# A change to a kernel

A Trainium2 kernel in raw Bass. Each change is traced through the code before it is run; then its result is given, and at the end why.

## The inputs

From the reference program:

~~~python
kernel_name = 'mk_adj_preln_d2_adj_r2_659172'
_drawn_inputs = setup_inputs
def setup_inputs(seed: int=0):
    np.random.seed(seed)
    _w = jnp.asarray
    def _rec_inputs():
        import jax
        import jax.numpy as jnp
        _gk = jax.random.key(seed)
        x = -0.0005207 + 1.001 * jax.random.normal(jax.random.fold_in(_gk, 1), (8192, 128), jnp.float32)
        _a = jax.random.bernoulli(jax.random.fold_in(_gk, 2), 0.00195312, (8192, 8192))
        _a = jnp.logical_or(_a, jnp.swapaxes(_a, -1, -2))
        _a = jnp.logical_or(_a, jnp.eye(8192, dtype=bool))
        _af = _a.astype(jnp.float32)
        adj = _af
        return (x, adj)
    x, adj = _rec_inputs()
    def _L0_gnn_setup():
        import jax, jax.numpy as jnp
        import numpy as np
        N = 4096
        D = 128
        ALPHA = 0.2
        NEG_INF = -9000000000000000.0
        key = jax.random.key(seed)
        k1, k2, k3, k4, k5, k6 = jax.random.split(key, 6)
        inputs = jax.random.normal(k1, (N, D), dtype=jnp.float32)
        adj = (jax.random.uniform(k2, (N, N)) < 32.0 / N).astype(jnp.float32)
        adj = jnp.maximum(adj, jnp.eye(N, dtype=jnp.float32))
        cmt_weight = jax.random.uniform(k3, (N, 1), dtype=jnp.float32)
        W = jax.random.normal(k4, (D, D), dtype=jnp.float32) * (1.0 / np.sqrt(D))
        a1 = jax.random.normal(k5, (D, 1), dtype=jnp.float32) * 0.1
        a2 = jax.random.normal(k6, (D, 1), dtype=jnp.float32) * 0.1
        return {'inputs': inputs, 'adj': adj, 'cmt_weight': cmt_weight, 'W': W, 'a1': a1, 'a2': a2}
    _L0_gnn_all = _L0_gnn_setup()
    _L0_gnn_in = {k: v for k, v in _L0_gnn_all.items() if k in ('cmt_weight', 'W', 'a1', 'a2')}
    del _L0_gnn_all
    def _L1_gnn_setup():
        import jax, jax.numpy as jnp
        import numpy as np
        N = 10000
        D = 128
        F = 128
        K = F // 8
        key = jax.random.key(seed)
        k1, k2, k3, k4, k5 = jax.random.split(key, 5)
        h = jax.random.normal(k1, (N, D), dtype=jnp.float32)
        adj = jax.random.uniform(k2, (N, N), dtype=jnp.float32)
        W1 = jax.random.normal(k3, (D, K), dtype=jnp.float32) * 0.05
        W2 = jax.random.normal(k4, (K, D, F), dtype=jnp.float32) * 0.05
        b = jax.random.normal(k5, (K, F), dtype=jnp.float32) * 0.05
        return {'h': h, 'adj': adj, 'W1': W1, 'W2': W2, 'b': b}
    _L1_gnn_all = _L1_gnn_setup()
    _L1_gnn_in = {k: v for k, v in _L1_gnn_all.items() if k in ('W1', 'W2', 'b')}
    del _L1_gnn_all
    return {'x': x, 'adj': adj, 'L0_gnn_cmt_weight': _L0_gnn_in['cmt_weight'], 'L0_gnn_W': _L0_gnn_in['W'], 'L0_gnn_a1': _L0_gnn_in['a1'], 'L0_gnn_a2': _L0_gnn_in['a2'], 'L1_gnn_W1': _L1_gnn_in['W1'], 'L1_gnn_W2': _L1_gnn_in['W2'], 'L1_gnn_b': _L1_gnn_in['b']}
def setup_inputs(seed=0):
    import zlib
    import numpy as np
    out = dict(_drawn_inputs(seed))
    spreads = {}
    factors = {'L0_gnn_a1': 6.427, 'L1_gnn_b': 6.357}
    for name, (base, spread) in spreads.items():
        noise = np.random.default_rng([zlib.crc32(name.encode()), seed]).standard_normal(out[name].shape)
        drawn = base * np.exp(spread * noise) if base else spread * noise
        out[name] = jnp.asarray(drawn.astype(out[name].dtype))
    for name, factor in factors.items():
        out[name] = (out[name] * factor).astype(out[name].dtype)
    return out
~~~

## The kernel

This version passes the check below. Parts that the changes do not touch are left out, as marked.

~~~python
from contextlib import ExitStack
import concourse.bass as bass
from concourse import mybir
FP32 = mybir.dt.float32
BF16 = mybir.dt.bfloat16
FP32R = mybir.dt.float32r
U8 = mybir.dt.uint8
U16 = mybir.dt.uint16
ALU = mybir.AluOpType
ACT = mybir.ActivationFunctionType
AX = mybir.AxisListType
EPS = 1e-5
SLOPE = 0.2
EDGE = 64.0
def build(nc, x, adj, W, a1, a2, W1, W2, b, out):
    N, D = x.shape
    K = W1.shape[1]
    P = 128
    T = 8
    BLK = P * T
    NB = N // BLK
    NT = NB * T
    C = T // 2
    HB = 512
    IT = NB // 2
    HT = T // 2
# ... lines 27 to 30 left out
    zrow_d = nc.dram_tensor("zrow_d", [NT, P], FP32).ap()
    maskT_d = nc.dram_tensor("maskT_d", [NB, NB, P, C * BLK], U16).ap()
    msg_d = nc.dram_tensor("msg_d", [P, NT, 2 * D], FP32R).ap()
    keep_d = nc.dram_tensor("keep_d", [P, NT, 2 * D], FP32).ap()
    credit_d = nc.dram_tensor("credit_d", [1, P], FP32).ap()
    ctx = ExitStack()
    with ctx:
        def sb(name, shape, dt=FP32):
            return ctx.enter_context(nc.sbuf_tensor(name, shape, dt))
        def bank(name):
            return ctx.enter_context(nc.psum_tensor(name, [P, HB], FP32))
        def sem(name):
            return ctx.enter_context(nc.semaphore(name))
        adj_sb = sb("adj_sb", [P, 4, HT * BLK])
# ... lines 45 to 47 left out
        msgs = nc.alloc_sbuf_tensor_at("msgs", [P, NT, 2, D], FP32R, offset=msgs_at)
        mask32 = sb("mask32", [P, 2, 2, BLK], FP32R)
# ... lines 50 to 52 left out
        ut = sb("ut", [P, T, D + 1])
# ... lines 54 to 64 left out
        keep = sb("keep", [P, 2, 2 * D])
        msg = sb("msg", [P, 2, 2 * D], FP32R)
        msg32 = sb("msg32", [P, D])
# ... lines 68 to 106 left out
        masks = adj_sb[:, :, :].rearrange("p s n -> p (s n)").bitcast(U8)\
# ... lines 108 to 114 left out
        ot_ps = [bank("ot_ps0"), bank("ot_ps1"), bank("ot_ps2")]
# ... lines 116 to 121 left out
        ROW = D + 1
        GROUPS = [(0, 3), (3, 6), (6, 8)]
        NODE = h_ps[:, D:D + K]
        BIAS = h_ps[:, D + K:D + K + D]
# ... lines 126 to 146 left out
        turned = sem("turned")
        evicted = sem("evicted")
        mt_stored = [sem("mt_stored0"), sem("mt_stored1")]
        p_ready = sem("p_ready")
        p_used = [sem(f"p_used{r}") for r in range(4)]
        ot_copied = sem("ot_copied")
        den_step = sem("den_step")
        den_read = sem("den_read")
        xt_in = sem("xt_in")
        u_read = sem("u_read")
        x1_step = sem("x1_step")
        mv_done = sem("mv_done")
        std_done = sem("std_done")
        rstd_done = sem("rstd_done")
        xn_done = sem("xn_done")
# ... lines 162 to 164 left out
        node_copied = sem("node_copied")
        hw_done = sem("hw_done")
        hw_scaled = [sem("hw_scaled0"), sem("hw_scaled1")]
        fold_step = sem("fold_step")
        prod_read = sem("prod_read")
        cut_step = sem("cut_step")
        kept = sem("kept")
        msg_out = [sem("msg_out0"), sem("msg_out1")]
        keep_out = [sem("keep_out0"), sem("keep_out1")]
        msgs_in = [sem(f"msgs_in{s}") for s in range(NB)]
        masks_in = [sem(f"masks_in{q}") for q in range(4)]
        keeps_in = sem("keeps_in")
        conv_dve = sem("conv_dve")
        conv_act = sem("conv_act")
        conv_used = [[sem(f"conv_used{r}{h}") for h in range(2)] for r in range(2)]
# ... lines 180 to 190 left out
        PERIOD = 7
        def on_dve(first, t, ib):
            return ib == 0 or (first and t < T * PERIOD and t % PERIOD in (1, 4))
        def dve_count(first, t, ib):
            return sum(on_dve(first, v, h) for v in range(NT) for h in range(2) if (v, h) <= (t, ib))
        def act_count(first, t, ib):
            return sum(not on_dve(first, v, h) for v in range(NT) for h in range(2) if (v, h) <= (t, ib))
        first_dve = dve_count(True, NT, 0)
        first_act = act_count(True, NT, 0)
        def ends_block(jg):
            return isinstance(jg, int) and jg == IT - 1
        def attention_loop(eng, turn, start_block=None, end_block=None, alone=False):
            def one_block(ib, finish, last):
                if start_block:
                    start_block(ib, last)
                if alone or not finish:
                    turn(ib * IT, ib, 0, finish, False)
                with eng.Fori(1 if alone or not finish else 0, IT - 1) as jg:
                    turn(ib * IT + jg, ib, jg, finish, False)
                turn(ib * IT + IT - 1, ib, IT - 1, finish, last)
                if end_block:
                    end_block(ib)
            one_block(0, False, False)
            with eng.Fori(0, NB - 2) as before:
                one_block(before + 1, True, False)
            one_block(NB - 1, True, True)
        @block.sync
        def _(sp):
            for i in range(NB):
                sp.dma_start(wh[:, i * T:(i + 1) * T, :], x_v[i]).then_inc(x_in, 16)
            sp.dma_start(w_sb[:, :], W).then_inc(par_in, 16)
            sp.dma_start(a12[:, 0:1], a1).then_inc(par_in, 16)
            sp.dma_start(a12[:, 1:2], a2).then_inc(par_in, 16)
            sp.dma_start(b_sb[:, :], b).then_inc(par_in, 16)
            sp.dma_start(wcat[:, K * D:K * D + K], W1).then_inc(par_in, 16)
            sp.dma_start(wcat[:, 0:K * D].rearrange("c (k f) -> c k f", f=D),
                         W2.rearrange("k c f -> c k f")).then_inc(w2_in, 16)
            def turn(i, ib, jg, finish, last):
                for p in range(2):
                    for h in range(2):
                        q = 2 * p + h
                        sp.wait_ge(adj_cast[q], i)
                        sp.dma_start(adj_sb[:, q, :].rearrange("p (t n) -> p t n", n=BLK),
                                     adj_v[bass.ds(ib, 1), :, h * HT:(h + 1) * HT,
                                           bass.ds((2 * jg + p) * BLK, BLK)].rearrange("i p t n -> (i p) t n"))\
                          .then_inc(adj_in[q], 16)
            attention_loop(sp, turn)
            for q in range(4):
                sp.wait_ge(adj_cast[q], NB * IT)
            for p in range(2):
                sp.wait_ge(mt_stored[p], 16 * 2 * IT)
            def load_messages(s):
                sp.dma_start(msgs[:, s * T:(s + 1) * T, :, :].rearrange("p n c f -> p (n c f)").bitcast(FP32),
                             msg_d[:, s * T:(s + 1) * T, :].rearrange("p n f -> p (n f)").bitcast(FP32))\
                  .then_inc(msgs_in[s], 16)
            def load_masks(ii, s):
                q = s % 4
                if isinstance(ii, int) and s >= 4:
                    sp.wait_ge(conv_dve, dve_count(True, (s - 3) * T - 1, 1))
                    sp.wait_ge(conv_act, act_count(True, (s - 3) * T - 1, 1))
                elif not isinstance(ii, int):
                    sp.wait_ge(conv_dve, first_dve + (ii - 1) * NT + (s - 3) * T)
                    sp.sem_inc(past_sp, 1)
                    sp.wait_ge(conv_act, first_act + (ii - 1) * NT + (s - 3) * T)
                    sp.sem_inc(past_sp, 1)
                sp.dma_start(masks_w[:, q, :, :],
                             maskT_d[s, bass.ds(2 * ii, 2), :, :].rearrange("i p w -> p i w"))\
                  .then_inc(masks_in[q], 16)
            def load_kept(ii):
                sp.wait_ge(out_ready, ii * 4 + 4)
                sp.dma_start(keeps[:, :, :], keep_d[:, bass.ds(2 * T * ii, 2 * T), :]).then_inc(keeps_in, 16)
            for s in range(4):
                load_masks(0, s)
            sp.wait_ge(turned, C * NB * NB)
            for p in range(2):
                sp.wait_ge(mt_stored[p], 16 * NB * IT)
            for r in range(4):
                sp.wait_ge(p_used[r], 4 * NB * IT)
            for s in range(NB):
                sp.wait_ge(kept, (s + 1) * T + 2)
                load_messages(s)
                if s >= 4:
                    load_masks(0, s)
            load_kept(0)
            with sp.Fori(0, NB // 2 - 1) as before:
                for s in range(NB):
                    load_masks(before + 1, s)
                load_kept(before + 1)
        @block.gpsimd
        def _(pool):
            pool.sem_inc(prod_read, 1)
            pool.sem_inc(kept, 1)
            pool.memset(ident[:, :], 0.0).then_inc(consts, 1)
            pool.memset(ident16[:, :], 0.0).then_inc(consts, 1)
# ... lines 285 to 292 left out
            for stored in (msg_out[1], keep_out[1]):
                pool.dma_start(credit_d, ones[0:1, :]).then_inc(stored, 16)
                pool.wait_ge(stored, 16)
            def confirm(p, count):
                pool.wait_ge(msg_out[p], 16 * count)
                pool.wait_ge(keep_out[p], 16 * count)
                pool.sem_inc(kept, 1)
            def finish_tile(p, u, m):
                confirm(1 - p, u + 1)
                for g in range(2):
                    pool.wait_ge(hw_scaled[g], 2 * m + 3)
                for r, n in enumerate((8, 4, 2)):
                    if r:
                        pool.wait_ge(fold_step, 3 * m + r)
                    pool.tensor_tensor(prod[:, 0:n, :], prod[:, 0:n, :], prod[:, n:2 * n, :], ALU.add)\
                        .then_inc(fold_step, 1)
                pool.wait_ge(fold_step, 3 * m + 3)
                pool.tensor_tensor(msg32[:, :], prod[:, 0, :], prod[:, 1, :], ALU.add).then_inc(prod_read, 1)
                high, low = msg[:, p, 0:D], msg[:, p, D:2 * D]
                pool.wait_ge(prod_read, m + 2)
                pool.sem_inc(past_pool, 1)
                pool.tensor_copy(high, msg32[:, :]).then_inc(cut_step, 1)
                pool.wait_ge(cut_step, 2 * m + 1)
                pool.tensor_tensor(low, msg32[:, :], high.bitcast(FP32), ALU.subtract).then_inc(cut_step, 1)
                pool.wait_ge(cut_step, 2 * m + 2)
                pool.sem_inc(past_pool, 1)
                pool.dma_start(msg_d[:, bass.ds(m, 1), :].bitcast(FP32), msg[:, p:p + 1, :].bitcast(FP32))\
                    .then_inc(msg_out[p], 16)
                pool.wait_ge(node_copied, 2 * m + 3)
                pool.wait_ge(xn_done, m + 1)
                pool.sem_inc(past_pool, 1)
                pool.dma_start(keep_d[:, bass.ds(m, 1), :], keep[:, p:p + 1, :]).then_inc(keep_out[p], 16)
            def load_z(ib):
                pool.dma_start(zbf[:, bass.ds((ib % 2) * BLK, BLK)],
                               zrow_d[bass.ds(ib * T, T), :].rearrange("t p -> (t p)").partition_broadcast(P))\
                    .then_inc(zb_in, 16)
            pool.wait_ge(z_stored, 16)
            load_z(0)
            def start_block(ib, last):
                if not last:
                    pool.wait_ge(zb_in, 16 * (ib + 1))
                    pool.wait_ge(p_ready, T * NB * ib)
                    load_z(ib + 1)
            def finish_block(ib):
                with pool.Fori(0, IT) as jg:
                    for p in range(2):
                        u = ib * IT + jg
                        finish_tile(p, u, 2 * u + p)
            start_block(0, False)
            with pool.Fori(0, NB - 2) as before:
                start_block(before + 1, False)
                finish_block(before)
            finish_block(NB - 2)
            finish_block(NB - 1)
            confirm(1, IT * NB + 1)
        @block.scalar
        def _(act):
            act.sem_inc(node_copied, 1)
            act.sem_inc(hw_scaled[0], 1)
            act.sem_inc(hw_scaled[1], 1)
            act.wait_ge(setup_pe, 2)
            act.activation(tr_sb[:, :], u_ps[:, 0:D], ACT.Copy).then_inc(setup_act, 1)
            act.activation(w1T, u_ps[0:K, D:2 * D], ACT.Copy).then_inc(setup_act, 1)
            act.wait_ge(setup_pe, 4)
            act.activation(wa[:, :], h_ps[:, 0:2], ACT.Copy).then_inc(setup_act, 1)
            act.activation(wcat[:, K * D + K:], h_ps[:, D:2 * D], ACT.Copy).then_inc(setup_act, 1)
            act.wait_ge(consts, 7)
            act.sem_inc(out_stored, 32)
            act.wait_ge(mv8_done, 1)
            act.activation(std8, mv8[:, :, 1], ACT.Sqrt, bias=eps[:, :]).then_inc(std8_done, 1)
            def project(i):
                for g in range(2):
                    act.wait_ge(xnT_done, 2 * i + g + 1)
                    act.wait_ge(wh_done, 2 * i)
                    act.activation(hT4[:, g, :], mt_ps[g][:, :], ACT.Relu,
                                   accum_out=hsum[:, bass.ds(2 * i + g, 1)]).then_inc(hT_done, 1)
                for g in range(2):
                    act.wait_ge(wh_done, 2 * i + g + 1)
                    act.activation(wh[:, bass.ds(T * i + 4 * g, 4), :],
                                   ot_ps[g][:, :].rearrange("p (t f) -> p t f", f=D), ACT.Copy).then_inc(wh_copied, 1)
            project(0)
            with act.Fori(1, NB) as i:
                project(i)
            def cast(q, part, count, turned_before):
                act.wait_ge(adj_in[q], 16 * count)
                act.wait_ge(turned, turned_before)
                t = q % 2 * HT + part * (HT // 2)
                ins = act.activation(m8[:, q // 2, t:t + HT // 2, :].rearrange("p t n -> p (t n)"),
                                     adj_sb[:, q, part * (HT // 2) * BLK:(part + 1) * (HT // 2) * BLK], ACT.Copy,
                                     scale=EDGE)
                if part == 1:
                    ins.then_inc(adj_cast[q], 1)
            def evict(chunk, k, p, use):
                act.wait_ge(turned, chunk + 1)
                if k == 0 and not (isinstance(use, int) and use == 0):
                    act.wait_ge(p_ready, T * (2 * use + p - 1))
                    act.wait_ge(mt_stored[p], 16 * use)
                act.activation(mt[:, p, k, :], mt_ps[k % 2][:, :].bitcast(U16), ACT.Copy).then_inc(evicted, 1)
            for q in range(4):
                for part in range(2 if q < 3 else 1):
# ... lines 393 to 399 left out
            act.wait_ge(setup_pe, 8)
            act.activation(whsum[:, :], u_ps[:, 0:D], ACT.Copy).then_inc(setup_act, 1)
            act.activation(zT[:, :], u_ps[0:NT, D:D + P], ACT.Copy).then_inc(setup_act, 1)
            act.wait_ge(setup_act, 9)
            act.dma_start(zrow_d, zT[:, :]).then_inc(z_stored, 16)
            evict(0, 0, 0, 0)
            evict(1, 1, 0, 0)
            def relu_h(m):
                act.wait_ge(hps_done, m + 2)
                act.activation(hT[:, :], h_ps[:, 0:D], ACT.Relu).then_inc(h_done, 1)
            def finish_tile(k, p, u, m, t, pb, cast_ahead=None, relu_done=False):
                if k == 1:
                    act.wait_ge(mv_done, m + 2)
                    act.activation(std[:, :], mv[:, 1:2], ACT.Sqrt, bias=eps[:, :]).then_inc(std_done, 1)
                if k == 2:
                    if cast_ahead:
                        cast_ahead()
                if k == 2:
                    if not relu_done:
                        relu_h(m)
                    act.wait_ge(node_done, m + 1)
                    act.activation(node[:, :], NODE, ACT.Copy).then_inc(node_copied, 1)
                    act.wait_ge(kept, m + 1)
                    act.activation(keep[:, p, D:2 * D], BIAS, ACT.Copy).then_inc(node_copied, 1)
                    act.wait_ge(node_copied, 2 * m + 3)
                    act.wait_ge(prod_read, m + 1)
                if k >= 2:
                    for g in ((0, 1) if k == 2 else (2, 3)):
                        act.wait_ge(hw_done, 4 * m + g + 1)
                        for j in range(4):
                            head = 4 * g + j
                            ins = act.activation(prod[:, head, :], hw_ps[g % 2][:, j * D:(j + 1) * D], ACT.Copy,
                                                 scale=node[:, head:head + 1])
                        ins.then_inc(hw_scaled[g % 2], 1)
            def load_xt(pb):
                act.wait_ge(mv_done, T * pb + 1)
                act.dma_start(xt[:, :, :], x_v[bass.ds(pb, 1)].rearrange("i p t f -> (i p) t f")).then_inc(xt_in, 16)
            def start_block(ib, last):
                if not (isinstance(ib, int) and ib == 0):
                    load_xt(ib - 1)
            def turn(i, ib, jg, finish, last):
                for p in range(2):
                    n = 2 * i + p
                    for k in range(C):
                        if k < 2:
                            evict(C * n + k + 2, k + 2, p, 0)
                        elif not (last and p == 1):
                            evict(C * n + k + 2, k - 2, 1 - p, i + p)
                        if k == 2:
                            act.wait_ge(evicted, C * n + C)
                            act.dma_start(maskT_d[bass.ds(2 * jg + p, 1), bass.ds(ib, 1), :, :]
                                          .rearrange("s i p w -> (s i p) w"),
                                          mt[:, p, :, :].rearrange("p c n -> p (c n)")).then_inc(mt_stored[p], 16)
                        ahead = None if last else lambda: cast(2 * p, 1, i + 2, C * n + C)
                        if finish:
                            u = i - IT
                            finish_tile(k, p, u, 2 * u + p, 2 * jg + p, ib - 1, ahead)
                        elif k == 2 and ahead:
                            ahead()
                        if k == 0:
                            if not (last and p == 1):
                                cast(3 if p == 0 else 1, 1, i + 1 + p, C * n)
                        if k == 1 and not last:
                            cast(2 * p, 0, i + 2, C * n + C)
                        if k == 2 and not last:
                            cast(2 * p + 1, 0, i + 2, C * n + C)
            def end_block(ib):
                act.wait_ge(p_used[3], 4 * IT * (ib + 1))
                if not (isinstance(ib, int) and ib == 0):
                    act.wait_ge(u_read, T * ib)
                    act.wait_ge(den_read, ib)
                for h, (t0, t1) in enumerate(GROUPS):
                    act.activation(ut[:, t0:t1, :].rearrange("p t f -> p (t f)"),
                                   ot_ps[h][:, 0:(t1 - t0) * ROW], ACT.Copy).then_inc(ot_copied, 1)
            attention_loop(act, turn, start_block, end_block)
            load_xt(NB - 1)
            def convert(ii, first, t):
                s, r = t // T, t % 2
                for ib in range(2):
                    if not on_dve(first, t, ib):
                        act.wait_ge(masks_in[s % 4], 16 * (ii * (NB // 4) + s // 4 + 1))
                        if not (first and t < 2):
                            act.wait_ge(conv_used[r][ib], ii * (NT // 2) + t // 2)
                        act.activation(mask32[:, r, ib, :], masks[:, s % 4, ib, t % T // 2, :, t % 2], ACT.Copy)\
                           .then_inc(conv_act, 1)
            def take_bank(ii, ib):
                act.wait_ge(conv_used[1][ib], (ii + 1) * (NT // 2))
                act.wait_ge(y_turned, 4 * ii + 4)
                act.activation(yT[:, 2 * ib * HB:(2 * ib + 1) * HB], acc_ps[2 * ib][:, :], ACT.Copy, scale=1.0 / EDGE)\
                   .then_inc(y_act, 1)
            def store_out(ii, h):
                act.wait_ge(out_ready, 4 * ii + 2 * h + 6)
                act.dma_start(out_v[bass.ds(2 * ii + h, 1)].rearrange("i p t f -> (i p) t f"),
                              outs[:, h * T:(h + 1) * T, :]).then_inc(out_stored, 16)
            for t in range(NT):
                mi, at = t // PERIOD, t % PERIOD
                if mi < T:
                    m = (NB - 1) * T + mi
                    u, p = (NB - 1) * IT + mi // 2, mi % 2
                    if at == 0:
                        finish_tile(1, p, u, m, mi, NB - 1)
                    elif at == 3:
                        relu_h(m)
                    elif at == 4:
                        finish_tile(2, p, u, m, mi, NB - 1, None, True)
                    elif at == 6:
                        finish_tile(3, p, u, m, mi, NB - 1)
                convert(0, True, t)
            act.wait_ge(prod_read, NT + 1)
            with act.Fori(1, NB // 2) as ii:
                for t in range(NT):
                    convert(ii, False, t)
                    if t == 0:
                        take_bank(ii - 1, 0)
# ... lines 514 to 522 left out
        def _(pe):
# ... lines 524 to 529 left out
            pe.wait_ge(setup_act, 2)
            pe.matmul(h_ps[:, 0:2], tr_sb[:, :], a12[:, :], start=True, stop=True).then_inc(setup_pe, 1)
            pe.matmul(h_ps[:, D:2 * D], w1T, b_sb[:, :], start=True, stop=True).then_inc(setup_pe, 1)
            pe.wait_ge(setup_act, 4)
            def project(i):
                pe.wait_ge(xn8_done, i + 1)
                pe.wait_ge(hT_done, 2 * i)
                for g in range(2):
                    for j in range(4):
                        ins = pe.transpose(mt_ps[g][:, j * D:(j + 1) * D], xn8[:, 4 * g + j, :], ident[:, :])
                    ins.then_inc(xnT_done, 1)
                for g in range(2):
                    pe.wait_ge(hT_done, 2 * i + g + 1)
                    pe.wait_ge(wh_copied, 2 * i)
                    for j in range(4):
                        rows = hT4[:, g, j * P:(j + 1) * P]
                        pe.matmul(ot_ps[g][:, j * D:(j + 1) * D], rows, w_sb[:, :], start=True, stop=True)
                        ins = pe.matmul(hw_ps[0][:, bass.ds(2 * T * i + 8 * g + 2 * j, 2)], rows, wa[:, :],
                                        start=True, stop=True)
                    ins.then_inc(wh_done, 1)
            project(0)
            with pe.Fori(1, NB) as i:
# ... lines 552 to 557 left out
            pe.wait_ge(setup_dve, 13)
            pe.matmul(u_ps[:, 0:D], hrep[:, :], w_sb[:, :], start=True, stop=True).then_inc(setup_pe, 1)
            pe.wait_ge(setup_act, 7)
            pe.transpose(u_ps[0:NT, D:D + P], zcol[:, :], ident[:, :]).then_inc(setup_pe, 1)
            def turn_mask(chunk, k, p, casts):
                if k == 0:
                    for h in range(2):
                        pe.wait_ge(adj_cast[2 * p + h], casts)
                if not (isinstance(chunk, int) and chunk < 2):
                    pe.wait_ge(evicted, chunk - 1)
                words = mt_ps[k % 2][:, :].bitcast(BF16)
                for t in range(T):
                    ins = pe.transpose(words[:, t * P:(t + 1) * P],
                                       m8[:, p, t, :].bitcast(BF16)[:, k:BLK // 2:C], ident16[:, :])
                ins.then_inc(turned, 1)
            turn_mask(0, 0, 0, 1)
            turn_mask(1, 1, 0, 1)
            def finish_tile(k, m, pb):
                if k == 2:
                    pe.wait_ge(h_done, m + 1)
                    pe.matmul(h_ps[:, D:D + K + D], hT[:, :], wcat[:, K * D:], start=True, stop=True)\
                      .then_inc(node_done, 1)
                if k >= 2:
                    for g in ((0, 1) if k == 2 else (2, 3)):
                        pe.wait_ge(hw_scaled[g % 2], 2 * m + g // 2 + 1)
                        pe.matmul(hw_ps[g % 2][:, :], hT[:, :], wcat[:, g * HB:(g + 1) * HB], start=True, stop=True)\
                          .then_inc(hw_done, 1)
            def finish_turn_h(m):
                pe.wait_ge(xn_done, m + 1)
                pe.wait_ge(node_copied, 2 * m + 1)
                pe.transpose(h_ps[:, 0:D], xn[:, :], ident[:, :]).then_inc(hps_done, 1)
            pe.wait_ge(w2_in, 16)
            pe.wait_ge(setup_act, 9)
            pe.wait_ge(wh_scaled, NB + 1)
            def start_block(ib, last):
                if not (isinstance(ib, int) and ib == 0):
                    pe.wait_ge(ot_copied, 3 * ib)
                for h in range(3):
                    pe.matmul(ot_ps[h][:, :], zeros16[:, :], zeros16[:, :].unsqueeze(1).to_broadcast([P, 4, P]), start=True, stop=False)
            def turn(i, ib, jg, finish, last):
                for p in range(2):
                    n = 2 * i + p
                    m = 2 * (i - IT) + p
                    for k in range(C):
                        if k < 2:
                            turn_mask(C * n + k + 2, k + 2, p, 0)
                        elif not (last and p == 1):
                            turn_mask(C * n + k + 2, k - 2, 1 - p, i + 1 + p)
                        for b_ in range(2):
                            r = 2 * (k % 2) + b_
                            pe.wait_ge(p_ready, 2 * (C * n + k) + b_ + 1)
                            end = ends_block(jg) and p == 1 and k == C - 1 and b_ == 1
                            rows = whx[:, bass.ds((2 * jg + p) * T + 2 * k + b_, 1), :].rearrange("p t f -> p (t f)")
                            for h, (t0, t1) in enumerate(GROUPS):
                                for t in range(t0, t1):
                                    ins = pe.matmul(ot_ps[h][:, (t - t0) * ROW:(t - t0 + 1) * ROW],
                                                    p_sb[:, r, t * P:(t + 1) * P], rows, start=False, stop=end and t == t1 - 1)
                            ins.then_inc(p_used[r], 1)
                            if finish and k == 2 and b_ == 0:
                                finish_turn_h(m)
                        if finish:
                            finish_tile(k, m, ib - 1)
            attention_loop(pe, turn, start_block)
            def turn_result(ii):
                pe.wait_ge(y_act, 2 * ii + 2)
                pe.wait_ge(y_dve, 2 * ii + 2)
                pe.wait_ge(out_ready, 4 * ii + 4)
                for g in range(4):
                    for j in range(4):
                        ins = pe.transpose(y_ps[g][:, j * P:(j + 1) * P],
                                           yT[:, (4 * g + j) * P:(4 * g + j + 1) * P], ident[:, :])
                    ins.then_inc(y_turned, 1)
            def gather(ii, first):
                for t in range(NT):
                    s, r = t // T, t % 2
                    if t % T == 0:
                        pe.wait_ge(msgs_in[s], 16)
                    for ib in range(2):
                        if t == 0 and not first:
                            pe.wait_ge(y_act, 2 * (ii - 1) + ib + 1)
                            pe.wait_ge(y_dve, 2 * (ii - 1) + ib + 1)
                        if first and on_dve(first, t, ib):
                            pe.wait_ge(conv_dve, dve_count(True, t, ib))
                        elif first:
                            pe.wait_ge(conv_act, act_count(True, t, ib))
                        elif on_dve(first, t, ib):
                            pe.wait_ge(conv_dve, first_dve + (ii - 1) * NT + t + 1)
                        else:
                            pe.wait_ge(conv_act, first_act + (ii - 1) * NT + t + 1)
                        pe.sem_inc(past_pe, 1)
                        for c in range(2):
                            for h in range(2):
                                ins = pe.matmul(acc_ps[2 * ib + h][:, :], msgs[:, t, c, :],
                                                mask32[:, r, ib, h * HB:(h + 1) * HB],
                                                start=t == 0 and c == 0, stop=t == NT - 1 and c == 1)
                        ins.then_inc(conv_used[r][ib], 1)
                    mi, at = t // PERIOD, t % PERIOD
                    if first and mi < T:
                        m = (NB - 1) * T + mi
                        if at == 1:
                            finish_turn_h(m)
                        elif at == 2:
                            finish_tile(2, m, NB - 1)
                        elif at == 4:
                            finish_tile(3, m, NB - 1)
                    if t == 1 and not first:
                        turn_result(ii - 1)
            pe.wait_ge(ot_copied, 3 * NB)
            pe.wait_ge(evicted, C * NB * NB)
            gather(0, True)
# ... lines 668 to 671 left out
        def _(dve):
# ... lines 673 to 675 left out
            with dve.Fori(0, NB) as i:
                for t in range(T):
                    ins = dve.bn_stats(stat8[:, bass.ds(T * i + t, 1), :].rearrange("p t s -> p (t s)"),
                                       wh[:, bass.ds(T * i + t, 1), :].rearrange("p t f -> p (t f)"))
                ins.then_inc(stats8, 1)
            dve.wait_ge(stats8, NB)
            for n in range(NT):
# ... lines 683 to 687 left out
            def norm(i):
                dve.wait_ge(xnT_done, 2 * i)
                for t in range(T):
                    ins = dve.tensor_scalar(xn8[:, t, :], wh[:, bass.ds(T * i + t, 1), :]
                                            .rearrange("p t f -> p (t f)"),
                                            mv8[:, bass.ds(T * i + t, 1), 0:1].rearrange("p t s -> p (t s)"),
                                            rstd8[:, bass.ds(T * i + t, 1)], ALU.subtract, ALU.mult)
                ins.then_inc(xn8_done, 1)
# ... lines 696 to 728 left out
            def finish_tile(k, p, u, m, t, pb):
                x1 = keep[:, p, 0:D]
                if k == 0:
                    dve.wait_ge(den_read, pb + 1)
                    dve.scalar_tensor_tensor(att[:, :], whsum[:, :], empty[:, bass.ds(t, 1)],
                                             ut[:, bass.ds(t, 1), 0:D].rearrange("p t f -> p (t f)"),
                                             ALU.mult, ALU.add).then_inc(u_read, 1)
                elif k == 1:
                    dve.wait_ge(u_read, m + 1)
                    dve.tensor_scalar(att[:, :], att[:, :], rden[:, bass.ds(t, 1)], 0.0, ALU.mult, ALU.max)\
                       .then_inc(x1_step, 1)
                    dve.wait_ge(x1_step, 3 * m + 1)
                    dve.wait_ge(xt_in, 16 * (pb + 1))
                    dve.wait_ge(kept, m + 1)
                    dve.tensor_tensor(x1, att[:, :], xt[:, bass.ds(t, 1), :].rearrange("p t f -> p (t f)"), ALU.add)\
                       .then_inc(x1_step, 1)
                    dve.wait_ge(x1_step, 3 * m + 2)
                    dve.bn_stats(stat[:, :], x1).then_inc(x1_step, 1)
                    dve.wait_ge(x1_step, 3 * m + 3)
                    dve.sem_inc(past_dve, 1)
                    dve.bn_aggr(mv[:, :], stat[:, :]).then_inc(mv_done, 1)
                elif k == 2:
                    dve.wait_ge(std_done, m + 1)
                    dve.reciprocal(rstd[:, :], std[:, :]).then_inc(rstd_done, 1)
                    dve.wait_ge(rstd_done, m + 1)
                    dve.wait_ge(hps_done, m + 1)
                    dve.tensor_scalar(xn[:, :], x1, mv[:, 0:1], rstd[:, :], ALU.subtract, ALU.mult)\
                       .then_inc(xn_done, 1)
            def weigh(n, i, ib, p, k, b_, tile):
                r = 2 * (k % 2) + b_
                dve.wait_ge(p_used[r], 4 * i + 2 * p + k // 2)
                dve.scalar_tensor_tensor(p_sb[:, r, :], zbf[:, bass.ds((ib % 2) * BLK, BLK)],
                                         qcol[:, bass.ds(tile + b_, 1)], mtb[:, p, k, :, b_],
                                         ALU.max, ALU.mult).then_inc(p_ready, 1)
            def turn(i, ib, jg, finish, last):
                for p in range(2):
                    n = 2 * i + p
                    u = i - IT
                    for k in range(C):
                        c = C * n + k
                        tile = (2 * jg + p) * T + 2 * k
                        dve.wait_ge(evicted, c + 1)
                        weighed = p == 0 and k == 0 and isinstance(jg, int) and jg == 0
                        if not weighed:
                            weigh(n, i, ib, p, k, 0, tile)
                        if finish and k < 3:
                            finish_tile(k, p, u, 2 * u + p, 2 * jg + p, ib - 1)
                        if not weighed:
                            weigh(n, i, ib, p, k, 1, tile)
            def start_weights(ib):
                dve.wait_ge(zb_in, 16 * (ib + 1))
                dve.wait_ge(evicted, C * NB * ib + 1)
                for b_ in range(2):
                    weigh(NB * ib, IT * ib, ib, 0, 0, b_, 0)
            def end_block(ib):
                if not (isinstance(ib, int) and ib == NB - 1):
                    start_weights(ib + 1)
                dve.wait_ge(ot_copied, 3 * ib + 3)
                dve.tensor_scalar(empty[:, :], ut[:, :, D], 0.0, None, ALU.is_equal).then_inc(den_step, 1)
                dve.wait_ge(den_step, 2 * ib + 1)
                dve.scalar_tensor_tensor(den[:, :], empty[:, :], float(N), ut[:, :, D], ALU.mult, ALU.add)\
                   .then_inc(den_step, 1)
                dve.wait_ge(den_step, 2 * ib + 2)
                dve.reciprocal(rden[:, :], den[:, :]).then_inc(den_read, 1)
            start_weights(0)
            attention_loop(dve, turn, None, end_block, alone=True)
            def convert(ii, first, t):
                s, r = t // T, t % 2
                for ib in range(2):
                    if on_dve(first, t, ib):
                        dve.wait_ge(masks_in[s % 4], 16 * (ii * (NB // 4) + s // 4 + 1))
                        if not (first and t < 2):
                            dve.wait_ge(conv_used[r][ib], ii * (NT // 2) + t // 2)
                        dve.tensor_copy(mask32[:, r, ib, :], masks[:, s % 4, ib, t % T // 2, :, t % 2])\
                           .then_inc(conv_dve, 1)
            def take_bank(ii, ib):
                h = 2 * ib + 1
                dve.wait_ge(conv_used[1][ib], (ii + 1) * (NT // 2))
                dve.wait_ge(y_turned, 4 * ii + 4)
                dve.tensor_scalar(yT[:, h * HB:(h + 1) * HB], acc_ps[h][:, :], 1.0 / EDGE, None, ALU.mult)\
                   .then_inc(y_dve, 1)
            def add_rows(ii, g):
                rows = outs[:, 4 * g:4 * g + 4, :]
                if g == 0:
                    dve.wait_ge(keeps_in, 16 * (ii + 1))
                    dve.wait_ge(out_stored, 32 * ii + 32)
                dve.wait_ge(y_turned, 4 * ii + g + 5)
                dve.tensor_tensor(rows, y_ps[g][:, :].rearrange("p (n f) -> p n f", f=D),
                                  keeps[:, 4 * g:4 * g + 4, D:2 * D], ALU.add).then_inc(y_step, 1)
                dve.wait_ge(y_step, 4 * ii + g + 1)
                dve.scalar_tensor_tensor(rows, rows, 0.0, keeps[:, 4 * g:4 * g + 4, 0:D], ALU.max, ALU.add)\
                   .then_inc(out_ready, 1)
            def finish_last(mi, steps):
                for k in steps:
                    finish_tile(k, mi % 2, (NB - 1) * IT + mi // 2, (NB - 1) * T + mi, mi, NB - 1)
            finish_last(0, (0, 1))
            for t in range(NT):
                mi, at = t // PERIOD, t % PERIOD
                if at == 1 and mi < T:
                    finish_last(mi, (2,))
                elif at == PERIOD - 1 and mi + 1 < T:
                    finish_last(mi + 1, (0, 1))
                convert(0, True, t)
            dve.wait_ge(prod_read, NT + 1)
            with dve.Fori(1, NB // 2) as ii:
                for t in range(NT):
                    convert(ii, False, t)
                    if t == 0:
                        take_bank(ii - 1, 0)
# ... lines 838 to 844 left out
_INS = ["x", "adj", "L0_gnn_W", "L0_gnn_a1", "L0_gnn_a2", "L1_gnn_W1", "L1_gnn_W2", "L1_gnn_b"]
def kernel(**inputs):
# ... lines 847 to 851 left out
    for name in _INS:
        a = _np.ascontiguousarray(inputs[name])
        arrays[f"in_{name}_dram"] = a
        args.append(nc.dram_tensor(f"in_{name}_dram", a.shape, mybir.dt.from_np(a.dtype), kind="ExternalInput").ap())
    shape = inputs["x"].shape
    args.append(nc.dram_tensor("out_0_dram", shape, FP32, kind="ExternalOutput").ap())
# ... lines 858 to 861 left out
~~~

## The check

Each version is built for the chip and then run in the instruction-level simulator with its race detector on. The run must end, and the outputs must be finite and agree with the reference within bounds. A version can fail by a data race, a semaphore race, a deadlock, NaN or inf, wrong values, a read of memory that it has not written, or a refusal by the build. The simulator fills memory that was never written with NaN and refuses most reads of bytes that still belong to an earlier tile. The race detector takes semaphore waits and drains, with what follows from them, as order. Queue order serves between TensorE's matmuls and transposes, except in the row-tile case below; on another engine it does not order a compute instruction's write after an earlier compute instruction's read, whatever the distance. It also counts as data races, when nothing orders them, two engines on one PSUM bank and 32-partition quadrant, reads included; two matmuls from different row tiles of one tiling mode into one bank and quadrant; and two Pool instructions in which different Q7 cores both read or both write the same 16 partitions, the cores being counted from each operand's start partition. A wait on an engine's compute instruction covers its earlier compute instructions. Most reads of SBUF or PSUM bytes last written under another tensor's name are refused, padding included.

## Change 1, to the kernel above

~~~diff
--- before.py
+++ after.py
@@ -150,6 +150,7 @@
         p_ready = sem("p_ready")
         p_used = [sem(f"p_used{r}") for r in range(4)]
         ot_copied = sem("ot_copied")
+        ot_done = sem("ot_done")
         den_step = sem("den_step")
         den_read = sem("den_read")
         xt_in = sem("xt_in")
@@ -251,7 +252,8 @@
                 elif not isinstance(ii, int):
                     sp.wait_ge(conv_dve, first_dve + (ii - 1) * NT + (s - 3) * T)
                     sp.sem_inc(past_sp, 1)
-                    sp.wait_ge(conv_act, first_act + (ii - 1) * NT + (s - 3) * T)
+                    done = act_count(True, (s + 5) * T - 1, 1) if s < 4 else first_act + (s - 3) * T
+                    sp.wait_ge(conv_act, (ii - 1) * NT + done)
                     sp.sem_inc(past_sp, 1)
                 sp.dma_start(masks_w[:, q, :, :],
                              maskT_d[s, bass.ds(2 * ii, 2), :, :].rearrange("i p w -> p i w"))\
@@ -266,15 +268,16 @@
                 sp.wait_ge(mt_stored[p], 16 * NB * IT)
             for r in range(4):
                 sp.wait_ge(p_used[r], 4 * NB * IT)
-            for s in range(NB):
+            for s in range(NB - 1):
                 sp.wait_ge(kept, (s + 1) * T + 2)
                 load_messages(s)
-                if s >= 4:
-                    load_masks(0, s)
+            for s in range(4, NB):
+                load_masks(0, s)
             load_kept(0)
             with sp.Fori(0, NB // 2 - 1) as before:
                 for s in range(NB):
                     load_masks(before + 1, s)
+                sp.wait_ge(kept, NT + 2)
                 load_kept(before + 1)
         @block.gpsimd
         def _(pool):
@@ -297,10 +300,7 @@
                 pool.wait_ge(msg_out[p], 16 * count)
                 pool.wait_ge(keep_out[p], 16 * count)
                 pool.sem_inc(kept, 1)
-            def finish_tile(p, u, m):
-                confirm(1 - p, u + 1)
-                for g in range(2):
-                    pool.wait_ge(hw_scaled[g], 2 * m + 3)
+            def fold(m):
                 for r, n in enumerate((8, 4, 2)):
                     if r:
                         pool.wait_ge(fold_step, 3 * m + r)
@@ -308,6 +308,11 @@
                         .then_inc(fold_step, 1)
                 pool.wait_ge(fold_step, 3 * m + 3)
                 pool.tensor_tensor(msg32[:, :], prod[:, 0, :], prod[:, 1, :], ALU.add).then_inc(prod_read, 1)
+            def finish_tile(p, u, m):
+                confirm(1 - p, u + 1)
+                for g in range(2):
+                    pool.wait_ge(hw_scaled[g], 2 * m + 3)
+                fold(m)
                 high, low = msg[:, p, 0:D], msg[:, p, D:2 * D]
                 pool.wait_ge(prod_read, m + 2)
                 pool.sem_inc(past_pool, 1)
@@ -343,8 +348,31 @@
                 start_block(before + 1, False)
                 finish_block(before)
             finish_block(NB - 2)
-            finish_block(NB - 1)
-            confirm(1, IT * NB + 1)
+            for r in range(4):
+                pool.wait_ge(p_used[r], 4 * NB * IT)
+            for p in range(2):
+                pool.wait_ge(mt_stored[p], 16 * NB * IT)
+            pool.wait_ge(turned, C * NB * NB)
+            for mi in range(T):
+                u, p, m = (NB - 1) * IT + mi // 2, mi % 2, (NB - 1) * T + mi
+                if mi == 0:
+                    confirm(1 - p, u + 1)
+                else:
+                    pool.wait_ge(keep_out[1 - p], 16 * (u + 1))
+                    pool.sem_inc(kept, 1)
+                for g in range(2):
+                    pool.wait_ge(hw_scaled[g], 2 * m + 3)
+                fold(m)
+                pool.wait_ge(prod_read, m + 2)
+                pool.tensor_copy(msgs[:, m, 0, :], msg32[:, :]).then_inc(cut_step, 1)
+                pool.wait_ge(cut_step, 2 * m + 1)
+                pool.tensor_tensor(msgs[:, m, 1, :], msg32[:, :], msgs[:, m, 0, :].bitcast(FP32), ALU.subtract)\
+                    .then_inc(cut_step, 1)
+                pool.wait_ge(node_copied, 2 * m + 3)
+                pool.wait_ge(xn_done, m + 1)
+                pool.dma_start(keep_d[:, m:m + 1, :], keep[:, p:p + 1, :]).then_inc(keep_out[p], 16)
+            pool.wait_ge(keep_out[1], 16 * (IT * NB + 1))
+            pool.sem_inc(kept, 1)
         @block.scalar
         def _(act):
             act.sem_inc(node_copied, 1)
@@ -434,9 +462,17 @@
             def load_xt(pb):
                 act.wait_ge(mv_done, T * pb + 1)
                 act.dma_start(xt[:, :, :], x_v[bass.ds(pb, 1)].rearrange("i p t f -> (i p) t f")).then_inc(xt_in, 16)
-            def start_block(ib, last):
+            def copy_sums(ib):
                 if not (isinstance(ib, int) and ib == 0):
-                    load_xt(ib - 1)
+                    act.wait_ge(u_read, T * ib)
+                    act.wait_ge(den_read, ib)
+                for h, (t0, t1) in enumerate(GROUPS):
+                    if h < 2:
+                        act.wait_ge(ot_done, 2 * ib + h + 1)
+                    else:
+                        act.wait_ge(p_used[3], 4 * IT * (ib + 1))
+                    act.activation(ut[:, t0:t1, :].rearrange("p t f -> p (t f)"),
+                                   ot_ps[h][:, 0:(t1 - t0) * ROW], ACT.Copy).then_inc(ot_copied, 1)
             def turn(i, ib, jg, finish, last):
                 for p in range(2):
                     n = 2 * i + p
@@ -450,6 +486,10 @@
                             act.dma_start(maskT_d[bass.ds(2 * jg + p, 1), bass.ds(ib, 1), :, :]
                                           .rearrange("s i p w -> (s i p) w"),
                                           mt[:, p, :, :].rearrange("p c n -> p (c n)")).then_inc(mt_stored[p], 16)
+                        if ends_block(jg) and p == 1 and k == 2:
+                            load_xt(ib)
+                        if ends_block(jg) and p == 1 and k == 3:
+                            copy_sums(ib)
                         ahead = None if last else lambda: cast(2 * p, 1, i + 2, C * n + C)
                         if finish:
                             u = i - IT
@@ -463,16 +503,7 @@
                             cast(2 * p, 0, i + 2, C * n + C)
                         if k == 2 and not last:
                             cast(2 * p + 1, 0, i + 2, C * n + C)
-            def end_block(ib):
-                act.wait_ge(p_used[3], 4 * IT * (ib + 1))
-                if not (isinstance(ib, int) and ib == 0):
-                    act.wait_ge(u_read, T * ib)
-                    act.wait_ge(den_read, ib)
-                for h, (t0, t1) in enumerate(GROUPS):
-                    act.activation(ut[:, t0:t1, :].rearrange("p t f -> p (t f)"),
-                                   ot_ps[h][:, 0:(t1 - t0) * ROW], ACT.Copy).then_inc(ot_copied, 1)
-            attention_loop(act, turn, start_block, end_block)
-            load_xt(NB - 1)
+            attention_loop(act, turn)
             def convert(ii, first, t):
                 s, r = t // T, t % 2
                 for ib in range(2):
@@ -491,6 +522,8 @@
                 act.wait_ge(out_ready, 4 * ii + 2 * h + 6)
                 act.dma_start(out_v[bass.ds(2 * ii + h, 1)].rearrange("i p t f -> (i p) t f"),
                               outs[:, h * T:(h + 1) * T, :]).then_inc(out_stored, 16)
+            for t in range(2):
+                convert(0, True, t)
             for t in range(NT):
                 mi, at = t // PERIOD, t % PERIOD
                 if mi < T:
@@ -504,7 +537,8 @@
                         finish_tile(2, p, u, m, mi, NB - 1, None, True)
                     elif at == 6:
                         finish_tile(3, p, u, m, mi, NB - 1)
-                convert(0, True, t)
+                if t >= 2:
+                    convert(0, True, t)
             act.wait_ge(prod_read, NT + 1)
             with act.Fori(1, NB // 2) as ii:
                 for t in range(NT):
@@ -590,9 +624,9 @@
             pe.wait_ge(setup_act, 9)
             pe.wait_ge(wh_scaled, NB + 1)
             def start_block(ib, last):
-                if not (isinstance(ib, int) and ib == 0):
-                    pe.wait_ge(ot_copied, 3 * ib)
                 for h in range(3):
+                    if not (isinstance(ib, int) and ib == 0):
+                        pe.wait_ge(ot_copied, 3 * ib - 2 + h)
                     pe.matmul(ot_ps[h][:, :], zeros16[:, :], zeros16[:, :].unsqueeze(1).to_broadcast([P, 4, P]), start=True, stop=False)
             def turn(i, ib, jg, finish, last):
                 for p in range(2):
@@ -612,6 +646,8 @@
                                 for t in range(t0, t1):
                                     ins = pe.matmul(ot_ps[h][:, (t - t0) * ROW:(t - t0 + 1) * ROW],
                                                     p_sb[:, r, t * P:(t + 1) * P], rows, start=False, stop=end and t == t1 - 1)
+                                if end and h < 2:
+                                    ins.then_inc(ot_done, 1)
                             ins.then_inc(p_used[r], 1)
                             if finish and k == 2 and b_ == 0:
                                 finish_turn_h(m)
@@ -630,7 +666,9 @@
             def gather(ii, first):
                 for t in range(NT):
                     s, r = t // T, t % 2
-                    if t % T == 0:
+                    if s == NB - 1:
+                        pe.wait_ge(cut_step, 2 * t + 2)
+                    elif t % T == 0:
                         pe.wait_ge(msgs_in[s], 16)
                     for ib in range(2):
                         if t == 0 and not first:
@@ -780,9 +818,21 @@
                 dve.wait_ge(evicted, C * NB * ib + 1)
                 for b_ in range(2):
                     weigh(NB * ib, IT * ib, ib, 0, 0, b_, 0)
+            def convert(ii, first, t):
+                s, r = t // T, t % 2
+                for ib in range(2):
+                    if on_dve(first, t, ib):
+                        dve.wait_ge(masks_in[s % 4], 16 * (ii * (NB // 4) + s // 4 + 1))
+                        if not (first and t < 2):
+                            dve.wait_ge(conv_used[r][ib], ii * (NT // 2) + t // 2)
+                        dve.tensor_copy(mask32[:, r, ib, :], masks[:, s % 4, ib, t % T // 2, :, t % 2])\
+                           .then_inc(conv_dve, 1)
             def end_block(ib):
                 if not (isinstance(ib, int) and ib == NB - 1):
                     start_weights(ib + 1)
+                else:
+                    for t in range(2):
+                        convert(0, True, t)
                 dve.wait_ge(ot_copied, 3 * ib + 3)
                 dve.tensor_scalar(empty[:, :], ut[:, :, D], 0.0, None, ALU.is_equal).then_inc(den_step, 1)
                 dve.wait_ge(den_step, 2 * ib + 1)
@@ -792,15 +842,6 @@
                 dve.reciprocal(rden[:, :], den[:, :]).then_inc(den_read, 1)
             start_weights(0)
             attention_loop(dve, turn, None, end_block, alone=True)
-            def convert(ii, first, t):
-                s, r = t // T, t % 2
-                for ib in range(2):
-                    if on_dve(first, t, ib):
-                        dve.wait_ge(masks_in[s % 4], 16 * (ii * (NB // 4) + s // 4 + 1))
-                        if not (first and t < 2):
-                            dve.wait_ge(conv_used[r][ib], ii * (NT // 2) + t // 2)
-                        dve.tensor_copy(mask32[:, r, ib, :], masks[:, s % 4, ib, t % T // 2, :, t % 2])\
-                           .then_inc(conv_dve, 1)
             def take_bank(ii, ib):
                 h = 2 * ib + 1
                 dve.wait_ge(conv_used[1][ib], (ii + 1) * (NT // 2))
@@ -828,7 +869,8 @@
                     finish_last(mi, (2,))
                 elif at == PERIOD - 1 and mi + 1 < T:
                     finish_last(mi + 1, (0, 1))
-                convert(0, True, t)
+                if t >= 2:
+                    convert(0, True, t)
             dve.wait_ge(prod_read, NT + 1)
             with dve.Fori(1, NB // 2) as ii:
                 for t in range(NT):
~~~

### Trace

1. Hunks in order, with N=8192, P=128, T=8, BLK=1024, NB=8, NT=64, C=4, IT=4.
- New semaphore `ot_done`.
- SP `load_masks`: new `conv_act` count for register `ii`, s<4.
- SP: `load_messages` only for s=0..6; masks 4..7 loaded afterwards; new `kept` wait before `load_kept(before + 1)`.
- Pool: `fold` split out. Block 7 writes `msgs[:, 56..63]` directly, with waits on `p_used`, `mt_stored` and `turned`.
- Act: `copy_sums` and `load_xt` move into the last turn of each block; converts 0 and 1 come earlier.
- PE: per-bank `ot_copied` wait, `ot_done` increments, `cut_step` wait for s=7.
- DVE: converts 0 and 1 move into the last `end_block`.

2. `conv_act` count. Act converts ib=1 except where t<56 and t%7 is 1 or 4, so `first_act` = 64-16 = 48. For s=0, quarter 0 was last read by tiles 32..39. `act_count(True, 39, 1)` = 40-12 = 28.
- ii=1: waits 28, exactly tile 39. The old line waited 48-24 = 24, which is less.
- ii=2: waits 64+28 = 92; needed 48+40 = 88, so the new wait is later but safe.
- s=1: 34 against 32 for later passes. s=2: 40 and 40. s=3: 48 and 48.

Can the larger count hang? It needs only later tiles of pass ii-1, whose masks SP has already issued. The unchanged `conv_dve` wait for ii=1 is 56, 64, 72, 80 against 52, 62, 72, 80 needed. Closed.

3. SP order. `kept` begins at 1, and tile m raises it to m+2. `load_messages(6)` waits 58, which tile 56's `confirm(1, 29)` gives: one credit plus 28 odd tiles. That confirm needs attention to end but no gather. Masks 4..7 then wait for tiles 7, 15, 23 and 31; PE has messages 0..6 by then. No cycle.
`load_kept(0)` reads rows 0..15, stored long before. Later loads wait `kept` 66: mi=1..7 give 59..65 and the final increment gives 66. The final wait, `keep_out[1]` 16*33, is the credit plus 32 odd tiles; tile 62 was waited at mi=7. DRAM reads are ordered.

4. Pool's new path, first trip m=56, p=0, u=28. `fold` ends with `.then_inc(prod_read, 1)`, and `prod_read` reaches 58 = m+2 before the copy reads `msg32`. The copy gives `cut_step` 113, waited as `2 * m + 1`; the subtract gives 114.
Is the unwaited subtract's read of `msg32` ordered before tile 57 rewrites `msg32`? Queue order alone would not do. `fold(57)` waits `fold_step` 3*57+1, incremented by a Pool compute instruction later than the subtract, and a wait on an engine's compute instruction covers its earlier compute instructions. The rewrite follows that wait. Closed. The same holds at m=60.
Core ownership: all operands start at the same partition, so each Q7 core stays on its own 16, and semaphore waits stand between dependent ops.

5. `keep` reuse. For mi=1, Pool waits `keep_out[0]` 16*(28+1): even tiles 0..56, 29 of them. For mi=2, `keep_out[1]` 16*30: credit plus 29 odd tiles, through tile 57. DVE and Act wait `kept, m + 1`, meaning tile m-2 is stored, so the slot is free. The keep DMA still waits `node_copied` and `xn_done`. The dropped `msg_out` waits belonged to stores no longer made.

6. `msgs` overlays earlier buffers; its offset is left out. Pool waits `p_used` 128 each, `mt_stored` 512 each and `turned` 256, the same three that SP puts ahead of its loads. They cover PE's last reads of weights, the mask stores and the turned bytes; DVE's weighing precedes `p_used` through `p_ready`. Old s=7 additionally had `kept` 66, but s=0 needed only 10, and nothing printed shows block-7 scratch in the overlay.
Legality: `tensor_copy` into FP32R and a subtract with a bitcast input are the operand kinds used for `msg`. PE reads bytes written under `msgs`. Removing `past_pool` increments matters only if some line waits on it; no printed line does.

7. PE gather at s=7 waits `cut_step` 2t+2: 114 at t=56, 128 at t=63. Both halves are covered, and Pool alone increments it. Can it hang? Tile 63's finishing steps are at t=49..55, before t=56's wait on PE, and later Pool work needs no further gather step. In later passes the wait is already met.

8. `copy_sums` in the last turn, p=1, k=3. `ot_done` reaches 2ib+1 after bank 0 and 2ib+2 after bank 1, raised by the last matmul of each; the Trainium skill says matmuls complete in program order. Bank 2 uses `p_used[3]` = 16(ib+1), whose last increment is that block's final one. Act therefore reads bank 0 while PE writes banks 1 and 2: different banks.
Does Act's new wait stall PE? To finish k=3, PE needs `turn_mask` chunk 4n+5 with `evicted` 4n+4 (Act's k=1), then `p_ready`. DVE needs `evicted` 4n+4 too. PE's `finish_tile(2)` needs `h_done` and the prior scalings, including `hw_scaled` 2m+1, all satisfied no later than Act's k=2. Nothing waits on Act's work after `copy_sums`. No deadlock.
`ut` reuse: `u_read` 8ib covers tile 8ib-1, read by DVE at k=0 of this same p=1; `den_read` ib covers the denominators.

9. PE restart. `ot_copied` 3ib-2+h: for ib=1 these are 1, 2, 3, one per bank in copy order. The zero matmul on bank 0 may run beside Act's read of bank 1, separate banks. For ib=7: 19, 20, 21. Correct.

10. `load_xt(ib)` at k=2 waits `mv_done` 8ib+1, meaning tile 8ib-1 has finished with `xt`; Act's k=1 already waited that value. ib=0 waits 1, the former value for that load. DVE reads it in block ib+1 or the tail under `xt_in` 16(pb+1). Only one load is ever in flight.

11. Early converts. DVE t=0 does ib=0; t=1 does both, giving `conv_dve` 1, 2, 3 as `dve_count` expects. Act does t=0, ib=1 only, and t=1 does nothing. `masks_in[0]` needs SP's mask load, which depends on casts and on stores of blocks 0 and 1, not on DVE's tail. `mask32` is its own `sb` tensor, written first here, and the gather's `conv_dve` and `conv_act` waits are unchanged. The converts precede DVE's `ot_copied` wait, but Act's copies do not need them.

12. Riskiest is Pool's direct write into overlaid `msgs` with the unwaited subtract. The three waits close the overlay as far as printed, and `fold_step` closes `msg32`. No fault was found; unseen offsets are the remaining risk. The forecast is a pass.

Verdict before the run: it passes the check (chance of passing: 83 in 100).

### Result

The version passed the check. It also gave the right result on a Trainium2 chip.

## Why change 1 passed

A near version failed with a data race:

~~~text
RaceCondition: Single-core race (core 0)
WRITE(adj_sb) without proper synchronization with prior op READ(adj_sb) which is Activation instruction #1938, but this WRITE is only synchronized with Activation instructions through #1937. The current op is SDMA packets on HWDGE queue of SP (qSPDynamicHW) engines 0,1,2,3,4,5,6,7,8,9,10,11,12,13,14,15 (#159 on engine 0).
Prior Instruction I-2228 : ACT Activation wait:S[conv_used11]>=23 out=[dt.float32r@mask32_set+3072:[[4096, 128], [1, 1024]]] in=[dt.uint8@adj_sb_set+30721:[[65536, 128], [2, 1024]], 0, 1, 0] func=ActivationFunctionType.Copy  update:S[conv_act]++1
[cut]
~~~

From that version to this one:

~~~diff
--- before.py
+++ after.py
@@ -253,5 +253,6 @@
                     sp.wait_ge(conv_dve, first_dve + (ii - 1) * NT + (s - 3) * T)
                     sp.sem_inc(past_sp, 1)
-                    sp.wait_ge(conv_act, first_act + (ii - 1) * NT + (s - 3) * T)
+                    done = act_count(True, (s + 5) * T - 1, 1) if s < 4 else first_act + (s - 3) * T
+                    sp.wait_ge(conv_act, (ii - 1) * NT + done)
                     sp.sem_inc(past_sp, 1)
                 sp.dma_start(masks_w[:, q, :, :],
~~~

The riskiest point is SP's refill of mask quarters for `ii`=1, because Act's conversions run unevenly in the first pass: `on_dve` takes tiles with `t % PERIOD in (1, 4)` below 56. Refilling quarter 1 (s=1) must follow Act's read for tile 47, and `act_count(True, 47, 1)` is 48-14 = 34. The line `done = act_count(True, (s + 5) * T - 1, 1) if s < 4 ...` waits for exactly that.

The near version waited 48-16 = 32, reached at tile 44. Its message fits tile 47: `conv_used11`>=23, `mask32_set+3072` (r=1, ib=1), the read being #1938. Order through #1937 likely comes from the `conv_dve` wait of 64: DVE's tile 49 follows PE's tile 47, ib=0, which follows PE's `finish_tile(3, m, NB - 1)` at t=46 and its `hw_scaled` waits.

The kernel before the change held the same 32. There `load_messages(7)` waited `kept` 66 before any second-pass mask load, which covers Act's t=55 finishing work and its earlier conversions. The change ends that loop at `NB - 1` and puts `sp.wait_ge(kept, NT + 2)` after the mask loads, so at s=1 the `conv_act` count alone must order Act's tile 47. At s=0 the `conv_dve` wait of 56 already orders Act's last read: DVE's tile 43 follows PE's tile 41, which follows PE's wait for Act's tile 40.

The deciding rule, from the check's statement and the message: of Act's compute instructions, a wait on one covers only it and the earlier ones.

The trace in hindsight. The forecast was right. Step 2 decided it: its 28, 34, 40 and 48 recount correctly and equal the first-pass needs. It noted that the old 24 was smaller but never said what had protected it; step 6 mentions `kept` 66 without linking the two, and step 12 ranks the `msgs` overlay as riskiest instead.

Step 7 is false in "Tile 63's finishing steps are at t=49..55": DVE runs its steps 0 and 1 for that tile at t=48, so the span is 48..55. Step 2's "exactly tile 39" is off by one: tile 39's ib=1 half is on DVE (39%7 is 4), so Act's 28th conversion is tile 38, its last read of quarter 0. Step 8's "Nothing waits on Act's work after `copy_sums`" is false as written: Act's `finish_tile` at k=3 follows it, and Pool waits on its `hw_scaled` 2m+3. What holds is that none of the waits in `copy_sums` depends on that work. Step 6 rested on the left-out `msgs` offset; the simulator pass settles the overlay for the simulator, and the chip run gave the right result.

To carry over. When a change removes or moves a wait ahead of a buffer refill, recount the remaining waits against the uneven first pass, since a steady-state count may have been covered only by the removed wait.
